# A change to a kernel

A Trainium2 kernel in raw Bass. Each change is traced through the code before it is run; then its result is given, and at the end why.

## The inputs

From the reference program:

~~~python
kernel_name = 'mk_flamingo_gated_d2_seqx_r2_4098f0'
~~~

The reference program's inputs, by name, type and shape:

~~~text
x: float32 [8, 100, 512]
ctx_1024: float32 [8, 722, 512]
mask_Bx1xSxS2_ik0: int32 [8, 1, 100, 722]
g_xattn: float32 [2]
g_ffn: float32 [2]
L0_xattn_w_q: float32 [512, 512]
L0_xattn_b_q: float32 [512]
L0_xattn_w_k: float32 [512, 512]
L0_xattn_b_k: float32 [512]
L0_xattn_w_v: float32 [512, 512]
L0_xattn_b_v: float32 [512]
L0_xattn_w_out: float32 [512, 512]
L0_xattn_b_out: float32 [512]
L0_ffn_gate_w: float32 [512, 64]
L0_ffn_shared_gate_w: float32 [512, 1]
L0_ffn_shared_gate_up_w: float32 [512, 2048]
L0_ffn_shared_down_w: float32 [1024, 512]
L0_ffn_expert_gate_up_w: float32 [64, 512, 512]
L0_ffn_expert_down_w: float32 [64, 256, 512]
L1_xattn_Wq: float32 [512, 512]
L1_xattn_bq: float32 [512]
L1_xattn_Wk: float32 [512, 512]
L1_xattn_bk: float32 [512]
L1_xattn_Wv: float32 [512, 512]
L1_xattn_bv: float32 [512]
L1_xattn_Wo: float32 [512, 512]
L1_xattn_bo: float32 [512]
L1_ffn_gate_w: float32 [512, 8]
L1_ffn_gate_b: float32 [8]
L1_ffn_sh_w1: float32 [512, 2048]
L1_ffn_sh_b1: float32 [2048]
L1_ffn_sh_w2: float32 [2048, 512]
L1_ffn_sh_b2: float32 [512]
L1_ffn_ew1: float32 [8, 512, 2048]
L1_ffn_eb1: float32 [8, 2048]
L1_ffn_ew2: float32 [8, 2048, 512]
L1_ffn_eb2: float32 [8, 512]
~~~

## The kernel

This version passes the check below. Parts that the changes do not touch are left out, as marked.

~~~python
import numpy as np
import concourse.bass as bass
from concourse import mybir
from contextlib import ExitStack
F32 = mybir.dt.float32
F32R = mybir.dt.float32r
I32 = mybir.dt.int32
U32 = mybir.dt.uint32
ALU = mybir.AluOpType
ACT = mybir.ActivationFunctionType
AX = mybir.AxisListType
P = 128
B, S, D = 8, 100, 512
SK = 722
H, DH = 16, 32
DC = D // P
HPC = P // DH
T = B * S
TH = T // 2
SEG = ((0, 512), (512, SK))
KC = -(-SK // P)
KTAIL = SK - (KC - 1) * P
NPIECE = 2 * DC + KC
E0, K0, CAP, I0, IS0 = 64, 8, 256, 256, 1024
E1, K1, I1 = 8, 2, 2048
TILES0 = (T * K0 + E0 * (P - 1)) // P // 2 * 2 + 2
TILES1 = (T * K1 + E1 * (P - 1)) // P
AHEAD0, AHEAD1 = 2, 1
SLOTS0, SLOTS1 = (TILES0 + AHEAD0) * P, (TILES1 + AHEAD1) * P
TOKEN_ROWS = T + P
MOE_ROWS = -(-TOKEN_ROWS // P) * P
MIN_PAIRS0 = K0 * (CAP // P) // 2
MIN_TILES1 = -(-T * K1 // P)
FULL = float(1 << 20)
EPS = 1e-5
PARTS = ((0, 0), (0, 1), (1, 0))
MASKED = -1.0e30
class Env:
    pass
def layer_norm(nc, env, with_rows, start_acc, loads):
    with ExitStack() as cx:
        def sb(n, s):
            return cx.enter_context(nc.sbuf_tensor(env.name(n), s, F32))
        def sem(n):
            return env.semaphore(n)
# ... lines 46 to 50 left out
        xn = env.acc if start_acc else sb("ln_xn", [S, B, D])
        pT = [cx.enter_context(nc.psum_tensor(env.name(f"ln_pT{n}"), [P, DC, S], F32)) for n in range(2)]
        stats_done, var_done, std_done, rstd_done = sem("stats_done"), sem("var_done"), sem("std_done"), sem("rstd_done")
        xn_done, turned, copied, rows_out = sem("xn_done"), sem("turned"), sem("copied"), sem("rows_out")
        with nc.Block() as block:
            @block.vector
            def _(dve):
# ... lines 58 to 67 left out
                for t in range(B):
                    dve.tensor_scalar(xn[:, t, :], x[:, t, :], mv[:, t, 0:1], rstd[:, t:t + 1],
                                      ALU.subtract, ALU.mult).then_inc(xn_done, 1)
            @block.scalar
            def _(act):
                act.wait_ge(var_done, B + 1)
                act.activation(std[:, :], stats[:, :, 0], ACT.Sqrt).then_inc(std_done, 1)
                for t in range(B):
                    act.wait_ge(turned, t + 1)
                    act.activation(xnT[:, :, t * S:(t + 1) * S], pT[t % 2][:, :, :], ACT.Copy).then_inc(copied, 1)
            @block.tensor
            def _(pe):
                for t in range(B):
# ... lines 81 to 85 left out
                    last.then_inc(turned, 1)
            @block.sync
            def _(sp):
                for dst, src, arrived in loads:
                    sp.dma_start(dst, src).then_inc(arrived, 16)
                if with_rows:
                    for t in range(B):
                        sp.wait_ge(xn_done, t + 1)
                        sp.dma_start(env.xn_rows[t * S:(t + 1) * S, :], xn[:, t, :]).then_inc(rows_out, 16)
                    sp.wait_ge(rows_out, 16 * B)
def attention(nc, env, layer, masked, w_q, b_q, w_k, b_k, w_v, b_v, w_o, b_o):
    with ExitStack() as cx:
        def sb(n, s, dt=F32):
            return cx.enter_context(nc.sbuf_tensor(env.name(n), s, dt))
        def sem(n):
            return env.semaphore(n)
        x, xnT, ident = env.x, env.xnT, env.ident
        wk = [sb(f"wk{part}", [P, DC, D], F32R) for part in ("_high", "_low")]
        wv = [sb(f"wv{part}", [P, DC, D], F32R) for part in ("_high", "_low")]
        wo = sb("wo", [P, DC, D])
        bq, bk, bv, bo = sb("bq", [P, DC]), sb("bk", [P, DC]), sb("bv", [P, DC]), sb("bo", [S, D])
        qT = sb("qT", [P, DC, T])
        q_done = sem("q_done")
        ctx = [sb(f"ctx{part}", [P, DC, SK], F32R) for part in ("_high", "_low")]
# ... lines 110 to 112 left out
        with ExitStack() as cq:
            wq, wk_raw, wv_raw = (cq.enter_context(nc.sbuf_tensor(env.name(n), [P, DC, D], F32))
# ... lines 115 to 124 left out
            w_in = env.semaphore("w_in")
            with nc.Block() as block:
                @block.sync
                def _(sp):
                    sp.dma_start(wo[:, :, :], w_o).then_inc(w_in, 16)
                    sp.dma_start(bk[:, :], b_k).then_inc(w_in, 16)
                    sp.dma_start(bv[:, :], b_v).then_inc(w_in, 16)
                    sp.dma_start(bo[:, :], b_o.broadcast_to([S, D])).then_inc(w_in, 16)
                    sp.wait_ge(w_in, 4 * 16)
# ... lines 134 to 145 left out
                def _(dve):
                    dve.wait_ge(wq_in, 32)
                    for n in range(2 * DC):
# ... lines 149 to 152 left out
                        if n in (1, 3):
                            raw_w, w = ((wk_raw, wk), (wv_raw, wv))[n // 2]
                            dve.wait_ge(high_done, n // 2 + 1)
                            dve.tensor_tensor(w[1][:, :, :], raw_w[:, :, :], w[0][:, :, :].bitcast(F32), ALU.subtract)
                        if 4 <= n < 4 + NS:
                            k0, k1 = list(SPLIT.values())[n - 4]
                            dve.wait_ge(high_ready, n - 3)
                            dve.tensor_tensor(ctx[1][:, :, k0:k1], first_raw[:, :, k0:k1],
                                              ctx[0][:, :, k0:k1].bitcast(F32), ALU.subtract).then_inc(low_ready, 1)
                @block.scalar
                def _(act):
                    for n, (raw_w, w) in enumerate(((wk_raw, wk), (wv_raw, wv))):
                        act.wait_ge(kv_in[n], 16)
                        act.activation(w[0][:, :, :], raw_w[:, :, :], ACT.Copy).then_inc(high_done, 1)
                    act.wait_ge(first_in, 16)
                    for k0, k1 in SPLIT.values():
                        act.activation(ctx[0][:, :, k0:k1], first_raw[:, :, k0:k1], ACT.Copy).then_inc(high_ready, 1)
        raw = xnT[:, :, 0:SK]
        kT = [sb(f"kT{part}", [P, DC, SK], F32R) for part in ("_high", "_low")]
        v = [sb(f"v{p}", [P, KC, D]) for p in range(2)]
        qz = [[sb(f"qz{n}{part}", [P, HPC, S], F32R) for part in ("_high", "_low")] for n in range(2)]
# ... lines 174 to 177 left out
        tmp = sb("res_tmp", [S, D])
# ... lines 179 to 182 left out
        if masked:
            zrow, zrow_done, rows_zeroed = sb("zrow", [P, D]), sem("zrow_done"), sem("rows_zeroed")
# ... lines 185 to 212 left out
        def make_piece(pe, what, b, first_batch=False):
# ... lines 214 to 220 left out
            for c in range(DC):
                for x, y in PARTS:
                    first, last_one = c == 0 and (x, y) == PARTS[0], c == DC - 1 and (x, y) == PARTS[-1]
# ... lines 224 to 238 left out
        def piece_rest(dve, what, b, p):
            pk = bank_of(what)
            if what[0] == "k":
                m, (k0, k1) = what[1], SEG[what[2]]
                dve.wait_ge(k_high, b * (2 * DC) + K_ORDER.index(what) + 1)
                dve.scalar_tensor_tensor(out=kT[1][:, m, k0:k1], in0=pk[:, 0:k1 - k0], scalar=bk[:, m:m + 1],
                                         in1=kT[0][:, m, k0:k1].bitcast(F32), op0=ALU.add, op1=ALU.subtract)\
# ... lines 246 to 250 left out
        def split_high(act, k0, k1):
            act.activation(ctx[0][:, :, k0:k1], raw[:, :, k0:k1], ACT.Copy).then_inc(high_ready, 1)
        def split_low(dve, k0, k1, n):
            dve.wait_ge(high_ready, n)
            dve.tensor_tensor(ctx[1][:, :, k0:k1], raw[:, :, k0:k1], ctx[0][:, :, k0:k1].bitcast(F32), ALU.subtract)\
                .then_inc(low_ready, 1)
# ... lines 257 to 262 left out
        with nc.Block() as block:
            @block.sync
            def _(sp):
# ... lines 266 to 271 left out
                if masked:
# ... lines 273 to 277 left out
                    sp.dma_start(env.xn_rows[T:TOKEN_ROWS, :], zrow[:, :]).then_inc(rows_zeroed, 16)
# ... lines 279 to 291 left out
            def _(pool):
                if masked:
                    pool.memset(zrow[:, :], 0.0).then_inc(zrow_done, 1)
                for p in range(2):
                    for part in range(2):
                        pool.memset(qz[p][part][:, :, :].bitcast(F32), 0.0).then_inc(zeroed, 1)
                    pool.memset(probs[p][:, SK:], 0.0).then_inc(zeroed, 1)
                pool.wait_ge(zeroed, 6)
                def serial(sem_, value):
                    pool.wait_ge(sem_, value)
                    pool.sem_inc(passed, 1)
                def prepare(b, p):
                    if masked:
                        if not isinstance(b, int):
                            pool.wait_ge(max_ready, b * H - H)
                            pool.sem_inc(passed, 1)
                        pool.wait_ge(mask_in, b * 16 + 16)
                        pool.sem_inc(passed, 1)
# ... lines 310 to 312 left out
                    for g in range(NG):
                        if not isinstance(b, int) or b * NG + g >= 2:
                            pool.wait_ge(s_mm, b * H + HPC * g - HPC)
                            pool.sem_inc(passed, 1)
                        for j in range(HPC):
                            rows = slice(j * DH, (j + 1) * DH)
                            src = qT[rows, g, b * S:(b + 1) * S] if isinstance(b, int) else qT[rows, g, bass.ds(b * S, S)]
                            n = b * (2 * H) + (2 * HPC * g + 2 * j)
                            high, low = (qz[g % 2][part][rows, j, :] for part in range(2))
                            pool.tensor_copy(high, src).then_inc(q_ready, 1)
                            serial(q_ready, n + 1)
                            pool.tensor_tensor(low, src, high.bitcast(F32), ALU.subtract).then_inc(q_ready, 1)
# ... lines 325 to 331 left out
            def _(pe):
                pe.sem_inc(pv_mm, 2)
                def scores(b, s, first_two=False):
# ... lines 335 to 340 left out
                    for k0, k1 in SEG:
                        for x, y in PARTS:
                            last = pe.matmul(ps[s % 2][0:S, k0:k1], qz[c % 2][x][:, j, :], kT[y][:, c, k0:k1],
                                             start=(x, y) == PARTS[0], stop=(x, y) == PARTS[-1])
# ... lines 345 to 396 left out
            def _(dve):
# ... lines 398 to 400 left out
                dve.sem_inc(res_done, 1)
# ... lines 402 to 409 left out
                def maximum(b, p, s):
                    if masked and s == 0:
                        dve.wait_ge(mask_ready, b + 1)
                        dve.sem_inc(passed, 1)
                    dve.wait_ge(s_mm, b * H + s + 1)
                    scores = scores_of(s)
                    if masked:
                        dve.sem_inc(passed, 1)
# ... lines 418 to 426 left out
                def body(b, p, more):
                    for step in range(2, H + 2):
# ... lines 429 to 433 left out
                        if more and step in SPLIT:
                            split_low(dve, *SPLIT[step], b * NS + NS + (list(SPLIT).index(step) + 1))
# ... lines 436 to 440 left out
                    xb = x[:, b:b + 1, :] if isinstance(b, int) else x[:, bass.ds(b, 1), :]
# ... lines 442 to 446 left out
            def _(act):
# ... lines 448 to 450 left out
                def turned(b, s):
                    act.wait_ge(pv_mm, b * NG + s // HPC + 1)
                    act.wait_ge(t_mm, b * H + s + 1)
                    g = s // HPC
                    act.activation(pTs[:, g % 2, s % HPC, :, :].rearrange("k (a c) q -> k a (c q)", a=2),
                                   pt[:, :, 0:3 * S], ACT.Copy).then_inc(t_out, 1)
# ... lines 457 to 468 left out
                turned(0, 0)
                def body(b, p, more):
                    for step in range(2, H + 2):
                        bb, _, s = at_step(b, p, step)
                        if more and step in SPLIT:
# ... lines 474 to 476 left out
                            split_high(act, *SPLIT[step])
# ... lines 478 to 483 left out
                        if step <= H or more:
                            tb, _, ts = at_step(b, p, step - 1)
                            turned(tb, ts)
                over_batches(act, body)
def dense_and_route(nc, env, layer, E, K, gate_w, gate_b, w_up, b_up, w_down, b_down):
    swiglu = layer == 0
    EX = E + 1 if swiglu else E
    FC = (IS0 if swiglu else I1) // P
    slots = SLOTS0 if swiglu else SLOTS1
    with ExitStack() as cx:
        def sb(n, s, dt=F32):
            return cx.enter_context(nc.sbuf_tensor(env.name(n), s, dt))
        def sem(n):
            return env.semaphore(n)
# ... lines 498 to 500 left out
        UPW = 2 * IS0 if swiglu else I1
        wg, hT = sb("wg", [P, DC, EX]), sb("hT", [P, FC, T])
        wu = sb("wu", [P, DC, UPW])
        wd = sb("wd", [P, 8, D])
        b1 = sb("b1", [P, FC])
        sg = [sb(f"sg{n}", [P, TH]) for n in range(2)]
        up = [sb(f"up{n}", [P, TH]) for n in range(2)]
        rowb = sb("rowb", [S, D])
        gb = sb("gb", [S, E])
        ones, before = sb("ones", [S, S]), sb("before", [S, S])
# ... lines 511 to 518 left out
        top, top_i = sb("top", [S, B, 8]), sb("top_i", [S, B, 8], U32)
        top_f = sb("top_f", [S, B, K])
        eq = sb("eq", [S, B, K, E])
        chosen, pos = sb("chosen", [S, B, E]), sb("pos", [S, B, E])
        weight = sb("weight", [S, B, K])
        posk, keep = sb("posk", [S, B, K]), sb("keep", [S, B, K])
        slot_now = [sb(f"slot_now{p}", [S, K], U32) for p in range(2)]
        entry_now = [sb(f"entry_now{p}", [S, K, 2]) for p in range(2)]
        slot_at = sb("slot_at", [S, B, K], U32)
        gate_in, up_in, small_in = sem("gate_in"), sem("up_in"), sem("small_in")
        layer_norm(nc, env, True, not swiglu, [(wg[:, :, :], gate_w, gate_in), (wu[:, :, :], w_up, up_in)] + (
            [] if swiglu else [(b1[:, :], b_up, up_in), (gb[:, :], gate_b.broadcast_to([S, E]), small_in),
                               (rowb[:, :], b_down.broadcast_to([S, D]), small_in)]))
# ... lines 532 to 538 stand in the diff
        by_level, by_tile = sb("by_level", [S, E, LV]), sb("by_tile", [1, NT, E])
        tiles, ends, base, cnt = sb("tiles", [S, E]), sb("ends", [S, E]), sb("base", [S, E]), sb("cnt", [S, E])
        full = sb("full", [S, B, E])
        texp, tcount = sb("texp", [1, NT]), sb("tcount", [1, 1])
        down_in, down2_in = sem("down_in"), sem("down2_in")
        unused_ready = sem("unused_ready")
        const_done, pool_step, table_zero = sem("const_done"), sem("pool_step"), sem("table_zero")
        logit_mm, route_step, exp_ready, exp_out = sem("logit_mm"), sem("route_step"), sem("exp_ready"), sem("exp_out")
        chosen_ready, pos_mm, slots_ready = sem("chosen_ready"), sem("pos_mm"), sem("slots_ready")
        up_mm, up_out, hidden, hidden_late = sem("up_mm"), sem("up_out"), sem("hidden"), sem("hidden_late")
        down_mm, down_out, acc_step = sem("down_mm"), sem("down_out"), sem("acc_step")
# ... lines 550 to 555 left out
        with nc.Block() as block:
            @block.sync
            def _(sp):
# ... lines 559 to 562 left out
                if NDH > 1:
                    sp.wait_ge(down_mm, B)
# ... lines 565 to 567 left out
            def _(pool):
                pool.memset(unused[:, :, 1:2], 0.0).then_inc(unused_ready, 1)
                pool.iota(unused_i[:, :], pattern=[[1, P]], base=T, channel_multiplier=0).then_inc(const_done, 1)
                pool.wait_ge(const_done, 1)
                pool.wait_ge(unused_ready, 1)
                pool.sem_inc(passed, 1)
# ... lines 574 to 585 left out
                pool.iota(tile_i[:, :], pattern=[[1, NT]], base=0, channel_multiplier=0).then_inc(const_done, 1)
                if swiglu:
                    for n in range(BY_POOL):
                        f, half = n // 2, n % 2
                        pool.wait_ge(up_out, n + 1)
                        pool.tensor_tensor(hT[:, f, half * TH:(half + 1) * TH], sg[n % 2][:, :], up[n % 2][:, :],
# ... lines 592 to 594 left out
                pool.sem_inc(passed, 1)
                def scatter(t, p):
                    tt = slice(t, t + 1) if isinstance(t, int) else bass.ds(t, 1)
# ... lines 598 to 602 left out
                    pool.sem_inc(passed, 1)
                    for k in range(K):
                        pool.indirect_dma_start(
                            out=env.slot_table[:, :], in_=entry_now[p][:, k, :], in_offset=None,
                            out_offset=bass.IndirectOffsetOnAxis(ap=slot_now[p][:, k:k + 1], axis=0))\
# ... lines 608 to 610 left out
                with pool.Fori(1, B // 2) as i:
                    for p in range(2):
                        pool.wait_ge(scattered[p], i * (16 * K))
                        pool.sem_inc(passed, 1)
# ... lines 615 to 618 left out
            def _(pe):
# ... lines 620 to 625 left out
                pe.wait_ge(up_in, 16 if swiglu else 32)
                for n in range(NP_):
# ... lines 628 to 640 left out
                    for dst, off in ((pg, 0), (pu, IS0))[:2 if swiglu else 1]:
# ... lines 642 to 644 left out
                    last.then_inc(up_mm, 1)
                pe.wait_ge(hidden if swiglu else up_out, BY_POOL if swiglu else NP_)
                if swiglu:
                    pe.wait_ge(hidden_late, NP_ - BY_POOL)
                for hf in range(NDH):
                    pe.wait_ge(down_in if hf == 0 else down2_in, 16)
                    for t in range(B):
# ... lines 652 to 657 left out
                        last.then_inc(down_mm, 1)
            @block.scalar
            def _(act):
                act.wait_ge(exp_ready, 1)
                act.activation(logit[:, :, :], logit[:, :, :], ACT.Exp).then_inc(exp_out, 1)
                if swiglu:
                    act.activation(z[:, :], z[:, :], ACT.Exp, scale=-1.0).then_inc(exp_out, 1)
                for n in range(NP_):
                    f, half = n // 2, n % 2
                    act.wait_ge(up_mm, n + 1)
                    if swiglu:
# ... lines 669 to 673 left out
                        act.activation(up[n % 2][:, :], pu[n % 2][:, 0:TH], ACT.Copy).then_inc(up_out, 1)
                    else:
                        act.activation(hT[:, f, half * TH:(half + 1) * TH], pg[n % 2][:, 0:TH], ACT.Gelu_apprx_tanh,
                                       bias=b1[:, f:f + 1]).then_inc(up_out, 1)
            @block.vector
            def _(dve):
                steps = [0]
                def link(ins):
                    steps[0] += 1
                    ins.then_inc(route_step, 1)
                    dve.wait_ge(route_step, steps[0])
                def over_experts(a):
                    return a.unsqueeze(2).broadcast_to([S, B, E])
                dve.wait_ge(logit_mm, 1)
                for q in range(2):
                    tiles4 = pl[:, q, 0:4 * EX].rearrange("s (t e) -> s t e", e=EX)
                    if swiglu:
                        dve.tensor_copy(z[:, 4 * q:4 * q + 4], tiles4[:, :, E])
                        link(dve.tensor_copy(logit[:, 4 * q:4 * q + 4, :], tiles4[:, :, 0:E]))
                    else:
                        if q == 0:
                            dve.wait_ge(small_in, 32)
                        link(dve.tensor_tensor(logit[:, 4 * q:4 * q + 4, :], tiles4,
                                               gb[:, :].unsqueeze(1).broadcast_to([S, 4, E]), ALU.add))
                link(dve.tensor_reduce(red[:, :], logit[:, :, :], AX.X, ALU.max))
                dve.tensor_tensor(logit[:, :, :], logit[:, :, :], over_experts(red[:, :]), ALU.subtract)\
                    .then_inc(exp_ready, 1)
                dve.wait_ge(exp_out, 2 if swiglu else 1)
                if swiglu:
# ... lines 703 to 716 left out
                for t in range(B):
                    link(dve.tensor_tensor(eq[:, t, :, :], iota_e[:, :].unsqueeze(1).broadcast_to([S, K, E]),
                                           top_f[:, t, :].unsqueeze(2).broadcast_to([S, K, E]), ALU.is_equal))
                    link(dve.tensor_reduce(chosen[:, t, :], eq[:, t, :, :].rearrange("s k e -> s e k"), AX.X, ALU.add))
                dve.sem_inc(chosen_ready, 1)
                link(dve.tensor_reduce(red[:, :], top[:, :, 0:K], AX.X, ALU.add))
                if not swiglu:
                    link(dve.tensor_scalar(red[:, :], red[:, :], 1e-9, None, ALU.add))
                link(dve.reciprocal(rsum[:, :], red[:, :]))
                link(dve.tensor_tensor(weight[:, :, :], top[:, :, 0:K],
                                       rsum[:, :].unsqueeze(2).broadcast_to([S, B, K]), ALU.mult))
                dve.wait_ge(pos_mm, 1)
                link(dve.tensor_copy(pos[:, :, :], ppos[:, 0:B * E].rearrange("s (t e) -> s t e", e=E)))
                if swiglu:
                    link(dve.tensor_scalar(full[:, :, :], pos[:, :, :], float(CAP), FULL, ALU.is_ge, ALU.mult))
                    link(dve.tensor_tensor(pos[:, :, :], pos[:, :, :], full[:, :, :], ALU.add))
                link(dve.tensor_copy(cnt[:, :], pcnt[:, 0:E]))
                link(dve.tensor_copy(lvl[:, :], lvl_i[:, :]))
                link(dve.tensor_tensor(by_level[:, :, :], cnt[:, :].unsqueeze(2).broadcast_to([S, E, LV]),
                                       lvl[:, :].unsqueeze(1).broadcast_to([S, E, LV]), ALU.is_gt))
                link(dve.tensor_reduce(tiles[:, :], by_level[:, :, :], AX.X, ALU.add))
                link(dve.tensor_tensor_scan(ends[:, :], ones[:, 0:E], tiles[:, :], 0.0, ALU.mult, ALU.add))
                link(dve.tensor_tensor(base[:, :], ends[:, :], tiles[:, :], ALU.subtract))
                link(dve.tensor_scalar(base[:, :], base[:, :], float(P), None, ALU.mult))
                link(dve.tensor_tensor(pos[:, :, :], pos[:, :, :],
                                       base[:, :].unsqueeze(1).broadcast_to([S, B, E]), ALU.add))
                link(dve.tensor_copy(tile_n[:, :], tile_i[:, :]))
                link(dve.tensor_tensor(by_tile[:, :, :], tile_n[:, :].unsqueeze(2).broadcast_to([1, NT, E]),
                                       ends[0:1, :].unsqueeze(1).broadcast_to([1, NT, E]), ALU.is_ge))
                link(dve.tensor_reduce(texp[:, :], by_tile[:, :, :], AX.X, ALU.add))
                link(dve.tensor_scalar(texp[:, :], texp[:, :], float(E - 1), None, ALU.min))
                link(dve.tensor_copy(env.tile_expert[:, 0:NT], texp[:, :]))
                step = 2 if swiglu else 1
                evens = tile_n[:, :].rearrange("a (n s) -> a n s", s=step)[:, :, 0]
                link(dve.tensor_scalar(texp[:, 0:NT // step], evens, ends[0:1, E - 1:E], None, ALU.is_lt))
                link(dve.tensor_reduce(tcount[:, :], texp[:, 0:NT // step], AX.X, ALU.add))
# ... lines 753 to 756 left out
                for t in range(B):
                    link(dve.tensor_tensor(eq[:, t, :, :], eq[:, t, :, :],
                                           pos[:, t, :].unsqueeze(1).broadcast_to([S, K, E]), ALU.mult))
                    link(dve.tensor_reduce(posk[:, t, :], eq[:, t, :, :], AX.X, ALU.add))
                if swiglu:
                    link(dve.tensor_scalar(keep[:, :, :], posk[:, :, :], FULL, None, ALU.is_lt))
                    link(dve.tensor_tensor(weight[:, :, :], weight[:, :, :], keep[:, :, :], ALU.mult))
                    link(dve.tensor_tensor(posk[:, :, :], posk[:, :, :], behind[:, :, :], ALU.subtract))
# ... lines 765 to 768 left out
                if swiglu:
                    for n in range(BY_POOL, NP_):
                        f, half = n // 2, n % 2
                        dve.wait_ge(up_out, n + 1)
                        dve.tensor_tensor(hT[:, f, half * TH:(half + 1) * TH], sg[n % 2][:, :], up[n % 2][:, :],
# ... lines 774 to 778 left out
                for n in range(NDH * B):
                    t = n % B
                    dve.wait_ge(down_mm, n + 1)
                    if swiglu:
# ... lines 783 to 789 left out
def slot_indices(nc, env, rows):
    with ExitStack() as cx:
        table = cx.enter_context(nc.sbuf_tensor(env.name("table"), [rows, P, 2], F32))
        pi = cx.enter_context(nc.psum_tensor(env.name("pi"), [P, 2, P], F32))
        loaded, turned, done = (env.semaphore(n) for n in ("loaded", "turned", "done"))
        with nc.Block() as block:
# ... lines 796 to 800 left out
            def _(dve):
                dve.wait_ge(turned, 1)
# ... lines 803 to 805 left out
            def _(pe):
# ... lines 807 to 809 left out
                last.then_inc(turned, 1)
def experts_swiglu(nc, env, w_gate_up, w_down):
    with ExitStack() as cx:
        def sb(n, s, dt=F32):
            return cx.enter_context(nc.sbuf_tensor(env.name(n), s, dt))
        def sem(n):
            return env.semaphore(n)
# ... lines 817 to 821 left out
        wdn = [sb(f"wdn{p}", [P, FI, D]) for p in range(2)]
        index_now = [sb(f"index_now{p}", [P, 1], U32) for p in range(2)]
        sum_at = sb("sum_at", [P, 1], U32)
        xg = [sb(f"xg{p}", [P, D]) for p in range(2)]
        xT = [sb(f"xT{p}", [P, DC, P]) for p in range(2)]
# ... lines 827 to 829 left out
        y = [sb(f"y{p}", [P, D]) for p in range(2)]
        px, ph = pb("px", [P, DC, P]), pb("ph", [P, 4, P])
        pgu = [pb(f"pgu{p}", [P, 2 * I0]) for p in range(2)]
        pd = [pb(f"pd{p}", [P, D]) for p in range(2)]
# ... lines 834 to 837 left out
        x_mm, x_ready, gu_mm, silu_done, h_ready = sem("x_mm"), sem("x_ready"), sem("gu_mm"), sem("silu_done"), sem("h_ready")
        h_mm, hT_ready, d_mm, y_ready = sem("h_mm"), sem("hT_ready"), sem("d_mm"), sem("y_ready")
        def last_pair_of(engine):
            return engine.value_load(env.tile_count[0:1, 1:2], min_val=MIN_PAIRS0 - 1, max_val=TILES0 // 2 - 1)
        def pairs_of(engine):
            return engine.value_load(env.tile_count[0:1, 0:1], min_val=MIN_PAIRS0, max_val=TILES0 // 2)
        with nc.Block() as block:
            @block.sync
            def _(sp):
                def expert_of(t):
                    at = slice(t, t + 1) if isinstance(t, int) else bass.ds(t, 1)
                    return sp.value_load(env.tile_expert[0:1, at], min_val=0, max_val=E0 - 1)
                def load_gate_up(t, p, again=True):
                    e = expert_of(t)
                    if again:
                        sp.wait_ge(gu_mm, t - 1)
                    sp.dma_start(wgu[p][:, :, :], w_gate_up[bass.ds(e, 1), :, :, :].rearrange("a p c n -> (a p) c n"))\
                        .then_inc(wgu_in[p], 16)
                def load_down(t, p, used=None):
                    e = expert_of(t)
                    if used is not None:
                        sp.wait_ge(d_mm, used)
                    sp.dma_start(wdn[p][:, :, :], w_down[bass.ds(e, 1), :, :, :].rearrange("a p c n -> (a p) c n"))\
# ... lines 861 to 876 left out
            def _(pool):
                n_pairs = pairs_of(pool)
                def fetch(t, p):
                    at = slice(t, t + 1) if isinstance(t, int) else bass.ds(t, 1)
                    pool.tensor_copy(index_now[p][:, :], env.slot_token[:, at]).then_inc(index_ready, 1)
                    pool.wait_ge(index_ready, t + 1)
                    pool.sem_inc(passed, 1)
                    pool.indirect_dma_start(
                        out=xg[p][:, :], out_offset=None, in_=env.xn_rows[:, :],
                        in_offset=bass.IndirectOffsetOnAxis(ap=index_now[p][:, 0:1], axis=0)).then_inc(x_in[p], 16)
                def fetch_next(i, p):
                    pool.wait_ge(x_mm, i * 2 + (p - 1))
                    pool.sem_inc(passed, 1)
                    pool.wait_ge(x_in[p], i * 16)
                    pool.sem_inc(passed, 1)
                    fetch(i * 2 + p, p)
                def add_rows(i, p, very_first=False):
                    t = i * 2 + p
                    at = slice(t, t + 1) if isinstance(t, int) else bass.ds(t, 1)
                    if not very_first:
                        pool.wait_ge(added, t * 16)
                        pool.sem_inc(passed, 1)
                    pool.tensor_copy(sum_at[:, :], env.slot_token[:, at]).then_inc(sum_at_ready, 1)
                    pool.wait_ge(sum_at_ready, t + 1)
                    pool.sem_inc(passed, 1)
                    pool.wait_ge(y_ready, t + 3)
                    pool.sem_inc(passed, 1)
                    pool.indirect_dma_start(
                        out=env.moe_sum[:, :], in_=y[p][:, :], in_offset=None, compute_op=ALU.add,
                        out_offset=bass.IndirectOffsetOnAxis(ap=sum_at[:, 0:1], axis=0)).then_inc(added, 16)
# ... lines 907 to 921 left out
                pool.sem_inc(passed, 1)
                for p in range(2):
                    pool.wait_ge(x_in[p], n_pairs * 16 + 16)
                    pool.sem_inc(passed, 1)
            @block.tensor
            def _(pe):
                n_pairs = pairs_of(pe)
                def rows_turned(p, arrived):
                    pe.wait_ge(x_in[p], arrived)
                    for c in range(DC):
                        last = pe.transpose(px[:, c, :], xg[p][:, c * P:(c + 1) * P], ident[:, :])
                    last.then_inc(x_mm, 1)
                def gate_up(t, i, p):
                    pe.wait_ge(wgu_in[p], i * 16 + 16)
                    pe.wait_ge(x_ready, t + 1)
                    for c in range(DC):
                        last = pe.matmul(pgu[p][:, :], xT[p][:, c, :], wgu[p][:, c, :], start=c == 0, stop=c == DC - 1)
                    last.then_inc(gu_mm, 1)
                def hidden_turned(t, p):
                    pe.wait_ge(h_ready, t + 1)
# ... lines 942 to 944 left out
                def down(t, i, p):
                    pe.wait_ge(wdn_in[p], i * 16 + 16)
                    pe.wait_ge(y_ready, t + 1)
                    pe.wait_ge(hT_ready, t + 1)
                    for f in range(FI):
                        last = pe.matmul(pd[p][:, :], hT[p][:, f, :], wdn[p][:, f, :], start=f == 0, stop=f == FI - 1)
                    last.then_inc(d_mm, 1)
                def tile(t, i, p, ib, first):
# ... lines 953 to 956 left out
                    if not first:
                        down(t - 1, ib, 1 - p)
# ... lines 959 to 965 left out
                down(n_pairs * 2 - 1, n_pairs - 1, 1)
            @block.scalar
            def _(act):
                n_pairs = pairs_of(act)
                act.sem_inc(y_ready, 2)
                def row_out(t, p, before=None):
# ... lines 972 to 974 left out
                    at = slice(t, t + 1) if isinstance(t, int) else bass.ds(t, 1)
                    act.activation(y[p][:, :], pd[p][:, :], ACT.Copy, scale=env.slot_weight[:, at]).then_inc(y_ready, 1)
# ... lines 977 to 994 left out
            def _(dve):
                n_pairs = pairs_of(dve)
                def rows_out(t, p):
                    dve.wait_ge(x_mm, t + 1)
                    dve.tensor_copy(xT[p][:, :, :], px[:, :, :]).then_inc(x_ready, 1)
                def hidden(t, p):
                    dve.wait_ge(silu_done, t + 1)
                    dve.tensor_tensor(h[p][:, :], sg[p][:, :], pgu[p][:, I0:], ALU.mult).then_inc(h_ready, 1)
                def hidden_out(t, p):
                    dve.wait_ge(h_mm, t + 1)
                    dve.tensor_copy(hT[p][:, :, :], ph[:, 0:FI, :]).then_inc(hT_ready, 1)
                def tile(t, p, first):
                    if not first:
                        hidden_out(t - 1, 1 - p)
                    rows_out(t + 1, 1 - p)
                    hidden(t, p)
                rows_out(0, 0)
# ... lines 1012 to 1016 left out
                hidden_out(n_pairs * 2 - 1, 1)
def experts_gelu(nc, env, w_chunks, b_up, b_down):
    with ExitStack() as cx:
        def sb(n, s, dt=F32):
            return cx.enter_context(nc.sbuf_tensor(env.name(n), s, dt))
        def sem(n):
            return env.semaphore(n)
        def pb(n, s):
            return cx.enter_context(nc.psum_tensor(env.name(n), s, F32))
        ident = env.ident
        NQ = I1 // 512
        FQ = 512 // P
# ... lines 1029 to 1035 stand in the diff
        px = pb("px", [P, DC, P])
        pu = [pb(f"pu{n}", [P, 512]) for n in range(2)]
        ph = [pb(f"ph{n}", [P, FQ, P]) for n in range(2)]
        pd = pb("pd", [P, D])
        w_in = [sem(f"w_in{q}") for q in range(NCH)]
# ... lines 1041 to 1054 stand in the diff
                for e in range(E1):
                    if e > 0:
                        ended = sp.value_load(env.tile_ends[0:1, e - 1:e], min_val=0, max_val=TILES1)
                    def load(dst, src, arrived, used, value):
                        if e > 0:
                            sp.wait_ge(arrived, 16 * e)
                            sp.wait_ge(used, value)
# ... lines 1062 to 1068 stand in the diff
                n_tiles = tiles_of(pool)
                def fetch(t):
                    at = slice(t, t + 1) if isinstance(t, int) else bass.ds(t, 1)
                    pool.tensor_copy(index_now[:, :], env.slot_token[:, at]).then_inc(index_ready, 1)
                    pool.wait_ge(index_ready, t + 1)
                    pool.sem_inc(passed, 1)
                    pool.indirect_dma_start(
                        out=xg[:, :], out_offset=None, in_=env.xn_rows[:, :],
                        in_offset=bass.IndirectOffsetOnAxis(ap=index_now[:, 0:1], axis=0)).then_inc(x_in, 16)
                def add_rows(t, very_first=False):
                    at = slice(t, t + 1) if isinstance(t, int) else bass.ds(t, 1)
                    if not very_first:
                        pool.wait_ge(added, t * 16)
                        pool.sem_inc(passed, 1)
                    pool.tensor_copy(sum_at[:, :], env.slot_token[:, at]).then_inc(sum_at_ready, 1)
                    pool.wait_ge(sum_at_ready, t + 1)
                    pool.sem_inc(passed, 1)
                    pool.wait_ge(y_ready, t + 2)
                    pool.sem_inc(passed, 1)
                    pool.indirect_dma_start(
                        out=env.moe_sum[:, :], in_=y[:, :], in_offset=None, compute_op=ALU.add,
                        out_offset=bass.IndirectOffsetOnAxis(ap=sum_at[:, 0:1], axis=0)).then_inc(added, 16)
                def fetch_next(t):
                    pool.wait_ge(x_mm, t)
                    pool.sem_inc(passed, 1)
                    fetch(t)
                fetch(0)
                fetch_next(1)
                fetch_next(2)
                add_rows(0, True)
                with pool.Fori(3, n_tiles + 1) as t:
                    fetch_next(t)
                    add_rows(t - 2)
                add_rows(last_tile_of(pool))
                pool.wait_ge(added, n_tiles * 16)
                pool.sem_inc(passed, 1)
# ... lines 1105 to 1111 stand in the diff
                        last = pe.transpose(px[:, c, :], xg[:, c * P:(c + 1) * P], ident[:, :])
                    last.then_inc(x_mm, 1)
                rows_turned(0)
# ... lines 1115 to 1126 stand in the diff
                            pe.wait_ge(hT_ready, t * NQ + q - 1)
                        for f in range(FQ):
                            last = pe.transpose(ph[q % 2][:, f, :], h[q % 2][:, f * P:(f + 1) * P], ident[:, :])
                        last.then_inc(h_mm, 1)
                    def down(q):
                        pe.wait_ge(w_in[NQ + q], e * 16 + 16)
                        pe.wait_ge(hT_ready, t * NQ + q + 1)
                        if q == 0:
                            pe.wait_ge(y_ready, t + 1)
# ... lines 1136 to 1174 stand in the diff
                    dve.wait_ge(h_mm, t * NQ + (q + 1))
                    dve.tensor_copy(hT[:, q * FQ:(q + 1) * FQ, :], ph[q % 2][:, :, :]).then_inc(hT_ready, 1)
                def tile(t, very_first=False):
# ... lines 1178 to 1190 stand in the diff
                        dve.wait_ge(added, t * 16)
                    at = slice(t, t + 1) if isinstance(t, int) else bass.ds(t, 1)
                    dve.tensor_scalar(y[:, :], yb[:, :], env.slot_weight[:, at], None, ALU.mult).then_inc(y_ready, 1)
                tile(0, True)
                with dve.Fori(1, n_tiles) as t:
                    tile(t)
def combine(nc, env, layer):
    with ExitStack() as cx:
        moe = cx.enter_context(nc.sbuf_tensor(env.name("moe"), [S, B, D], F32))
        sums_in = [env.semaphore(f"sums_in{t}") for t in range(B)]
        acc_done, done, out_done = env.semaphore("acc_done"), env.semaphore("done"), env.semaphore("out_done")
# ... lines 1202 to 1222 left out
def program(nc, a, out, stage=99):
    env = Env()
# ... lines 1225 to 1228 left out
    env.name = name
    held = []
    def semaphore(n):
        held.append(nc.alloc_semaphore(name(n)))
        return held[-1]
    env.semaphore = semaphore
# ... lines 1235 to 1238 left out
    env.out = out
    env.ctxT, env.mask = a["ctxT"], a["mask"]
    env.xn_rows = nc.dram_tensor("xn_rows", [TOKEN_ROWS, D], F32).ap()
    env.moe_sums = [nc.dram_tensor(f"moe_sum{l}", [MOE_ROWS, D], F32).ap() for l in range(2)]
    slot_tables = [nc.dram_tensor(f"slot_table{l}", [n, 2], F32).ap()
                   for l, n in enumerate((SLOTS0 + T * K0, SLOTS1))]
    with ExitStack() as cx:
        def sb(n, s, dt=F32):
            return cx.enter_context(nc.sbuf_tensor(n, s, dt))
        env.x, env.xnT, env.ident = sb("x", [S, B, D]), sb("xnT", [P, DC, T]), sb("ident", [P, P])
        env.gate = sb("gate", [P, 4])
        env.tile_expert, env.tile_count = sb("tile_expert", [1, TILES0], I32), sb("tile_count", [1, 2], I32)
        env.tile_ends = sb("tile_ends", [1, E0], I32)
        env.slot_token, env.slot_weight = sb("slot_token", [P, SLOTS0 // P], U32), sb("slot_weight", [P, SLOTS0 // P])
        with nc.semaphore("start_in") as start_in, nc.semaphore("ident_done") as ident_done, \
                nc.semaphore("gate_done") as gate_done, nc.Block() as block:
            @block.sync
            def _(sp):
                sp.dma_start(env.x[:, :, :], a["x"].rearrange("b s d -> s b d")).then_inc(start_in, 16)
                sp.dma_start(env.gate[:, 0:2], a["g_xattn"].broadcast_to([P, 2])).then_inc(start_in, 16)
                sp.dma_start(env.gate[:, 2:4], a["g_ffn"].broadcast_to([P, 2])).then_inc(start_in, 16)
# ... lines 1260 to 1274 left out
        if stage >= 1:
            with nc.sbuf_tensor("acc0", [S, B, D], F32) as env.acc:
# ... lines 1277 to 1285 left out
        if stage >= 3:
            with nc.sbuf_tensor("acc1", [S, B, D], F32) as env.acc:
                env.slot_table, env.moe_sum = slot_tables[1], env.moe_sums[1]
                dense_and_route(nc, env, 1, E1, K1, a["l1_gate"], a["l1_gate_b"], a["l1_up"], a["l1_up_b"],
# ... lines 1290 to 1293 left out
        if stage < 3:
            with nc.semaphore("dbg") as dbg, nc.Block() as block:
# ... lines 1296 to 1299 left out
def lay_out(i):
# ... lines 1301 to 1312 left out
    for n, m in (("wq", "w_q"), ("wk", "w_k"), ("wv", "w_v"), ("wo", "w_out")):
        o["l0_" + n] = rows(i["L0_xattn_" + m].T)
# ... lines 1315 to 1326 left out
    w1 = rows(i["L1_ffn_ew1"]).reshape(E1, P, DC, I1 // 512, 512).transpose(0, 3, 1, 2, 4)
    w2 = rows(i["L1_ffn_ew2"]).reshape(E1, P, I1 // 512, 4, D).transpose(0, 2, 1, 3, 4)
# ... lines 1329 to 1331 left out
def kernel(**inputs):
# ... lines 1333 to 1338 left out
    out = nc.dram_tensor("out", (B, S, D), F32, kind="ExternalOutput").ap()
# ... lines 1340 to 1342 left out
~~~

## The check

Each version is built for the chip and then run in the instruction-level simulator with its race detector on. The run must end, and the outputs must be finite and agree with the reference within bounds. A version can fail by a data race, a semaphore race, a deadlock, NaN or inf, wrong values, a read of memory that it has not written, or a refusal by the build. The simulator fills memory that was never written with NaN and refuses most reads of bytes that still belong to an earlier tile. The race detector takes semaphore waits and drains, with what follows from them, as order. Queue order serves between TensorE's matmuls and transposes, except in the row-tile case below; on another engine it does not order a compute instruction's write after an earlier compute instruction's read, whatever the distance. It also counts as data races, when nothing orders them, two engines on one PSUM bank and 32-partition quadrant, reads included; two matmuls from different row tiles of one tiling mode into one bank and quadrant; and two Pool instructions in which different Q7 cores both read or both write the same 16 partitions, the cores being counted from each operand's start partition. A wait on an engine's compute instruction covers its earlier compute instructions. Most reads of SBUF or PSUM bytes last written under another tensor's name are refused, padding included.

## Change 1, to the kernel above

~~~diff
--- before.py
+++ after.py
@@ -532,7 +532,7 @@
         pl = pb("pl", [S, 2, 512])
         pg, pu = [pb(f"pg{n}", [P, 512]) for n in range(2)], [pb(f"pu{n}", [P, 512]) for n in range(2)]
         ppos, pcnt = pb("ppos", [S, 512]), pb("pcnt", [S, 512])
-        NT = TILES0 if swiglu else TILES1
+        NT = TILES0 if swiglu else TILES1 + AHEAD1
         LV = CAP // P if swiglu else -(-T // P)
         lvl_i, lvl = sb("lvl_i", [S, LV], I32), sb("lvl", [S, LV])
         tile_i, tile_n = sb("tile_i", [1, NT], I32), sb("tile_n", [1, NT])
@@ -1029,7 +1029,12 @@
         NCH = 2 * NQ
         w = [sb(f"w{q}", [P, 4, 512]) for q in range(NCH)]
         b1, b2 = sb("b1", [P, I1]), sb("b2", [P, D])
-        index_now, xg, xT = sb("index_now", [P, 1], U32), sb("xg", [P, D]), sb("xT", [P, DC, P])
+        index_now, xg = sb("index_now", [P, 1], U32), sb("xg", [P, D])
+        xT = [sb(f"xT{part}", [P, DC, P], F32R) for part in ("_high", "_low")]
+        WS = (0, 1, 2, 1)
+        ws = [[sb(f"ws{n}{part}", [P, 4, 512], F32R) for part in ("_high", "_low")] for n in range(3)]
+        x_high = sem("x_high")
+        w_high, w_low = [sem(f"w_high{q}") for q in range(NQ)], [sem(f"w_low{q}") for q in range(NQ)]
         hb = [sb(f"hb{n}", [P, 512]) for n in range(2)]
         h = [sb(f"h{n}", [P, 512]) for n in range(2)]
         hT, y, yb = sb("hT", [P, I1 // P, P]), sb("y", [P, D]), sb("yb", [P, D])
@@ -1041,14 +1046,16 @@
         b1_in, b2_in, x_in, added = sem("b1_in"), sem("b2_in"), sem("x_in"), sem("added")
         sum_at, sum_at_ready, y_biased = sb("sum_at", [P, 1], U32), sem("sum_at_ready"), sem("y_biased")
         index_ready, passed = sem("index_ready"), sem("passed")
-        x_mm, x_ready, chunk_mm, biased, h_ready = sem("x_mm"), sem("x_ready"), sem("chunk_mm"), sem("biased"), sem("h_ready")
+        x_mm, x_ready, biased, h_ready = sem("x_mm"), sem("x_ready"), sem("biased"), sem("h_ready")
+        up_mm, down_mm = sem("up_mm"), sem("down_mm")
         h_mm, hT_ready, y_ready = sem("h_mm"), sem("hT_ready"), sem("y_ready")
         def last_tile_of(engine):
             return engine.value_load(env.tile_count[0:1, 1:2], min_val=MIN_TILES1 - 1, max_val=TILES1 - 1)
         def tiles_of(engine):
             return engine.value_load(env.tile_count[0:1, 0:1], min_val=MIN_TILES1, max_val=TILES1)
         def expert_of(engine, t):
-            return engine.value_load(env.tile_expert[0:1, bass.ds(t, 1)], min_val=0, max_val=E1 - 1)
+            at = slice(t, t + 1) if isinstance(t, int) else bass.ds(t, 1)
+            return engine.value_load(env.tile_expert[0:1, at], min_val=0, max_val=E1 - 1)
         with nc.Block() as block:
             @block.sync
             def _(sp):
@@ -1062,7 +1069,9 @@
                         sp.dma_start(dst, src).then_inc(arrived, 16)
                     load(b1[:, :], b_up[e:e + 1, :].broadcast_to([P, I1]), b1_in, biased, e and ended * NQ + 1)
                     for q in range(NCH):
-                        load(w[q][:, :, :], w_chunks[e, q], w_in[q], chunk_mm, e and ended * NCH + (q + 1))
+                        used, value = (w_low[q], e and ended + 1) if q < NQ else \
+                            (down_mm, e and ended * NQ + (q - NQ + 1))
+                        load(w[q][:, :, :], w_chunks[e, q], w_in[q], used, value)
                     load(b2[:, :], b_down[e:e + 1, :].broadcast_to([P, D]), b2_in, y_ready, e and ended + 1)
             @block.gpsimd
             def _(pool):
@@ -1105,7 +1114,7 @@
             @block.tensor
             def _(pe):
                 n_tiles = tiles_of(pe)
-                pe.sem_inc(chunk_mm, NCH)
+                pe.sem_inc(down_mm, NQ)
                 def rows_turned(t):
                     pe.wait_ge(x_in, t * 16 + 16)
                     for c in range(DC):
@@ -1115,12 +1124,15 @@
                 with pe.Fori(0, n_tiles) as t:
                     e = expert_of(pe, t)
                     def up(q):
-                        pe.wait_ge(w_in[q], e * 16 + 16)
+                        pe.wait_ge(w_low[q], t + 2)
                         if q >= 2:
                             pe.wait_ge(biased, t * NQ + q)
                         for c in range(DC):
-                            last = pe.matmul(pu[q % 2][:, :], xT[:, c, :], w[q][:, c, :], start=c == 0, stop=c == DC - 1)
-                        last.then_inc(chunk_mm, 1)
+                            for i, j in PARTS:
+                                last = pe.matmul(pu[q % 2][:, :], xT[i][:, c, :], ws[WS[q]][j][:, c, :],
+                                                 start=c == 0 and (i, j) == PARTS[0],
+                                                 stop=c == DC - 1 and (i, j) == PARTS[-1])
+                        last.then_inc(up_mm, 1)
                     def turned(q):
                         pe.wait_ge(h_ready, t * NQ + q + 1)
                         if q >= 2:
@@ -1136,39 +1148,78 @@
                         for f in range(FQ):
                             last = pe.matmul(pd[:, :], hT[:, q * FQ + f, :], w[NQ + q][:, f, :],
                                              start=q + f == 0, stop=(q == NQ - 1) and (f == FQ - 1))
-                        last.then_inc(chunk_mm, 1)
+                        last.then_inc(down_mm, 1)
                     pe.wait_ge(x_ready, t + 1)
                     up(0)
-                    for q in range(1, NQ):
-                        up(q)
-                        turned(q - 1)
+                    up(1)
+                    turned(0)
+                    up(2)
+                    turned(1)
+                    down(0)
+                    up(3)
+                    turned(2)
+                    down(1)
                     rows_turned(t + 1)
-                    down(0)
-                    turned(NQ - 1)
-                    for q in range(1, NQ):
-                        down(q)
+                    turned(3)
+                    down(2)
+                    down(3)
             @block.scalar
             def _(act):
                 n_tiles = tiles_of(act)
+                def split_high(t, q, e):
+                    act.wait_ge(w_in[q], e * 16 + 16)
+                    act.activation(ws[WS[q]][0][:, :, :], w[q][:, :, :], ACT.Copy).then_inc(w_high[q], 1)
+                def x_high_out(t):
+                    act.wait_ge(x_mm, t + 1)
+                    act.activation(xT[0][:, :, :], px[:, :, :], ACT.Copy).then_inc(x_high, 1)
+                e0 = expert_of(act, 0)
+                x_high_out(0)
+                for q in range(3):
+                    split_high(0, q, e0)
                 with act.Fori(0, n_tiles) as t:
-                    for q in range(NQ):
+                    e, e_next = expert_of(act, t), expert_of(act, t + 1)
+                    def gelu(q):
                         act.wait_ge(biased, t * NQ + q + 2)
                         if q >= 2:
                             act.wait_ge(h_mm, t * NQ + q - 1)
                         act.activation(h[q % 2][:, :], hb[q % 2][:, :], ACT.Gelu_apprx_tanh).then_inc(h_ready, 1)
+                    def chunk_used(q):
+                        act.wait_ge(up_mm, t * NQ + q + 1)
+                    gelu(0)
+                    gelu(1)
+                    chunk_used(1)
+                    split_high(t, 3, e)
+                    gelu(2)
+                    chunk_used(0)
+                    split_high(t + 1, 0, e_next)
+                    gelu(3)
+                    chunk_used(2)
+                    split_high(t + 1, 2, e_next)
+                    x_high_out(t + 1)
+                    chunk_used(3)
+                    split_high(t + 1, 1, e_next)
             @block.vector
             def _(dve):
                 n_tiles = tiles_of(dve)
                 dve.sem_inc(y_ready, 1)
                 dve.sem_inc(biased, 1)
-                def rows_out(t):
-                    dve.wait_ge(x_mm, t + 1)
-                    dve.tensor_copy(xT[:, :, :], px[:, :, :]).then_inc(x_ready, 1)
-                rows_out(0)
+                for q in range(NQ):
+                    dve.sem_inc(w_low[q], 1)
+                def split_low(t, q):
+                    dve.wait_ge(w_high[q], t + 1)
+                    dve.tensor_tensor(ws[WS[q]][1][:, :, :], w[q][:, :, :], ws[WS[q]][0][:, :, :].bitcast(F32),
+                                      ALU.subtract).then_inc(w_low[q], 1)
+                def x_low_out(t):
+                    dve.wait_ge(x_high, t + 1)
+                    dve.tensor_tensor(xT[1][:, :, :], px[:, :, :], xT[0][:, :, :].bitcast(F32), ALU.subtract)\
+                        .then_inc(x_ready, 1)
+                x_low_out(0)
+                for q in range(3):
+                    split_low(0, q)
                 def add_bias(t, q):
                     if q >= 2:
                         dve.wait_ge(h_ready, t * NQ + (q - 1))
-                    dve.wait_ge(chunk_mm, t * NCH + (NCH + q + 1))
+                    dve.wait_ge(up_mm, t * NQ + (q + 1))
                     dve.tensor_tensor(hb[q % 2][:, :], pu[q % 2][:, :], b1[:, q * 512:(q + 1) * 512], ALU.add)\
                         .then_inc(biased, 1)
                 def hidden_out(t, q):
@@ -1178,13 +1229,20 @@
                     e = expert_of(dve, t)
                     dve.wait_ge(b1_in, e * 16 + 16)
                     add_bias(t, 0)
-                    for q in range(1, NQ):
-                        add_bias(t, q)
-                        hidden_out(t, q - 1)
-                    rows_out(t + 1)
-                    hidden_out(t, NQ - 1)
+                    add_bias(t, 1)
+                    hidden_out(t, 0)
+                    split_low(t, 3)
+                    add_bias(t, 2)
+                    hidden_out(t, 1)
+                    split_low(t + 1, 0)
+                    add_bias(t, 3)
+                    hidden_out(t, 2)
+                    split_low(t + 1, 2)
+                    x_low_out(t + 1)
+                    hidden_out(t, 3)
+                    split_low(t + 1, 1)
                     dve.wait_ge(b2_in, e * 16 + 16)
-                    dve.wait_ge(chunk_mm, t * NCH + 2 * NCH)
+                    dve.wait_ge(down_mm, t * NQ + 2 * NQ)
                     dve.tensor_tensor(yb[:, :], pd[:, :], b2[:, :], ALU.add).then_inc(y_biased, 1)
                     dve.wait_ge(y_biased, t + 1)
                     if not very_first:
~~~

### Trace

1. The diff in order.
   - `NT` in layer 1 goes from `TILES1` to `TILES1 + AHEAD1`: `tile_i`, `tile_n`, `by_tile`, `texp`, and the columns written in `env.tile_expert`.
   - `xT` becomes a high/low F32R pair. New: `ws` (3 slots x 2 parts, 8 KiB each per partition), `x_high`, `w_high[4]`, `w_low[4]`.
   - `chunk_mm` is replaced by `up_mm` and `down_mm`; `expert_of` accepts an int.
   - SP: up chunks 0..3 are now reloaded after `w_low[q]`, down chunks 4..7 after `down_mm`.
   - PE: three products per up chunk, with `down` interleaved.
   - ACT: `split_high` and `x_high_out` are interleaved with the gelus.
   - DVE: `split_low` and `x_low_out` are interleaved with `add_bias` and `hidden_out`.

2. `NT`. `TILES1` = (1600 + 1016) // 128 = 20, so `NT` is 21, against 114 columns in `tile_expert`. For tile index 20, `by_tile` is 1 for every expert because `ends` is at most 20; the sum 8 is clipped to 7. The live-tile test `evens < ends[E-1]` gives 0 for index 20, so `tcount` does not change. `expert_of(act, t + 1)` at the last trip reads at most column 20, written by `tensor_copy(env.tile_expert[:, 0:NT], ...)`. This closes.

3. Space. In bytes per partition: `w` 65536, `ws` 49152, `b1` 8192, `b2` 2048, `xg` 2048, `xT` 4096, `hb` 4096, `h` 4096, `hT` 8192, `y` and `yb` 4096, about 151.6 thousand. The outer tensors `x` 16384, `xnT` 12800, `acc1` 16384, `ident` 512 and the small tables of about 1.7 thousand add some 47.7 thousand. The total of about 199.3 thousand lies below the roughly 208 KiB (212,992) that the Trainium skill's SBUF page gives as usable. It fits.

4. Operands. `split_high` is an ACT copy from SBUF to SBUF. `x_low_out` has one PSUM input (`px`) and one SBUF input on VectorE, within the one-PSUM-input rule. `split_low` has two SBUF inputs, both starting at partition 0. Each matmul has F32R on both sides and 512 fp32 columns, one bank. `start` is set only on the first of 12 products and the rest add. Legal.

5. Counts within one expert. `w_low[q]` starts at 1, and `split_low(t, q)` brings it to t + 2, which `up(q)` asks for. `up_mm` after `up(q)` of tile t is 4t + q + 1, as `add_bias` waits. `down_mm` starts at 4 and reaches 4t + 8 after tile t, the value DVE waits for before reading `pd`. `biased` starts at 1 and is 4t + q + 2 after `add_bias(t, q)`. These agree.

6. Does the reuse of `ws` slot 1 by chunks 1 and 3 race? `chunk_used(1)` waits `up_mm >= 4t + 2` before `split_high(t, 3, e)`, and `chunk_used(3)` precedes `split_high(t + 1, 1, e_next)`. The low half follows through `w_high`. Slots 0 and 2 have `chunk_used(0)` and `chunk_used(2)`. For `xT` and `px`, `x_high_out(t + 1)` waits `x_mm >= t + 2`, raised by `rows_turned(t + 1)` after `up(3)`; the DVE read follows `x_high`, and the next write of `px` comes after PE's `x_ready` wait. No race here.

7. One trip with the same expert, t = 0. PE: `up(0)`, `up(1)`, `turned(0)`, `up(2)`, `turned(1)`, `down(0)`. DVE: `add_bias(0,0)`, `add_bias(0,1)`, `hidden_out(0,0)`, `split_low(0,3)`, `add_bias(0,2)`, `hidden_out(0,1)`, `split_low(1,0)`. ACT reaches `split_high(0,3)` after `gelu(1)` and `up_mm >= 2`. `split_high(1,0)` needs `up_mm >= 1` and the chunk in `w[0]`, which is already there if the expert stays. The trip runs to its end.

8. What if tile t + 1 belongs to the next expert e + 1? ACT's `split_high(t + 1, 0, e_next)` runs `act.wait_ge(w_in[q], e * 16 + 16)` with the new expert, so SP must have loaded `w[0]` for it. SP issues its loads in program order, and the first for each expert is `load(b1[:, :], ..., b1_in, biased, e and ended * NQ + 1)`. The old constants fix the meaning of `ended`: `ended * NCH + (q + 1)` over a counter starting at `NCH` is the use of chunk q by tile `ended` - 1, so `ended` counts the tiles before this expert, here t + 1.

9. That wait needs `biased >= 4(t + 1) + 1`. By step 5 this value appears only after `add_bias(t, 3)`. With t = 1 as the last tile of its expert: `ended` = 2, SP waits for 9, and `add_bias(1, 2)` leaves `biased` at 4 + 2 + 2 = 8.

10. Where does DVE stand? Its order is `add_bias(t, 2)`, `hidden_out(t, 1)`, `split_low(t + 1, 0)`, `add_bias(t, 3)`. `split_low(t + 1, 0)` waits `w_high[0] >= t + 2`, raised only by ACT's `split_high(t + 1, 0, e_next)`. So DVE waits for ACT, ACT for the load of `w[0]`, SP for `biased`, and the missing increment sits behind DVE's own wait. The cycle is closed.

11. Can anything break it? `w[0]` is a single buffer with one loading queue. The load of `w[0]` itself would need only `w_low[0] >= ended + 1`, met early in the expert's last tile, but the `b1` load stands before it on SP. `biased` has no other increment than `dve.sem_inc(biased, 1)` and `add_bias`. PE cannot help: `up(3)` may complete, yet its bias add is still behind DVE's wait.

12. Does an expert change always occur? `K1` is 2, and the two choices of a token are distinct experts, so at least two experts own tiles and the tile list crosses from one to another. An empty expert between makes it worse, as its `b2` load waits `y_ready`. At the last trip `e_next` is 7, already loaded if expert 7 owns tiles. The crossing between experts is enough.

13. Weighing. Steps 2 to 7 find no earlier fault in the printed lines: space, operands, counts and buffer reuse hold. The four-party wait of steps 8 to 11 is certain on every schedule at the first crossing between experts in layer 1, before any output exists. The forecast is that the run stops there with DVE, ACT and SP waiting on each other.

Verdict before the run: it deadlocks (chance of passing: 3 in 100).

### Result

The version deadlocked.

~~~text
DeadlockException: Deadlock detected!
simulate(): machine quiescent with 7 timeline(s) still parked — deadlock:
  Core 0: ACT waits for SP, SP waits for DVE, DVE waits for ACT.
  The program has branches, so an instruction said to be still to come may never run.
  Core 0: ACT is stuck at I-13582 (Activation, kernel.py:1171): w_in0_484 (Sem188) is 16 and must be >= 32. SP I-12871 (DMACopy, kernel.py:1069) would add 16, but comes 2 instructions after I-12866, where SP is stuck; 6 more instructions would add to it.
  Core 0: SP is stuck at I-12866 (DMACopy, kernel.py:1069): biased_503 (Sem206) is 8 and must be >= 9. DVE I-13698 (TensorTensor, kernel.py:1223) adds 1 on each pass of its loop, and DVE is stuck in that loop at I-13719; 3 more instructions would add to it.
  Core 0: DVE is stuck at I-13719 (TensorTensor, kernel.py:1210): w_high0_463 (Sem180) is 2 and must be >= 3. ACT I-13582 (Activation, kernel.py:1171) adds 1 on each pass of its loop, and ACT is stuck in that loop at I-13582.
  Core 0: PE is stuck at I-13470 (EventSemaphore, just before kernel.py:1141): h_ready_504 (Sem207) is 7 and must be >= 8. ACT I-13557 (Activation, kernel.py:1185) adds 1 on each pass of its loop, and ACT is stuck in that loop at I-13582; 3 more instructions would add to it.
  Core 0: PL is stuck at I-13284 (EventSemaphore, just before kernel.py:1097): y_ready_509 (Sem212) is 2 and must be >= 3. DVE I-13744 (TensorScalarPtr, kernel.py:1251) would add 1, but comes 12 instructions after I-13719, where DVE is stuck.
~~~

## Trying a fix

Steps 8 to 11 found this fault. ACT at `w_in0` 16 of 32, SP at `biased` 8 of 9 and DVE at `w_high0` 2 of 3 form the cycle. A repair must let SP load the next expert's up chunks before its `b1`, whose guard for the old buffer must stay.

~~~diff
--- before.py
+++ after.py
@@ -1068,6 +1068,7 @@
                             sp.wait_ge(used, value)
                         sp.dma_start(dst, src).then_inc(arrived, 16)
-                    load(b1[:, :], b_up[e:e + 1, :].broadcast_to([P, I1]), b1_in, biased, e and ended * NQ + 1)
                     for q in range(NCH):
+                        if q == NQ:
+                            load(b1[:, :], b_up[e:e + 1, :].broadcast_to([P, I1]), b1_in, biased, e and ended * NQ + 1)
                         used, value = (w_low[q], e and ended + 1) if q < NQ else \
                             (down_mm, e and ended * NQ + (q - NQ + 1))
~~~

The four up loads wait only for `w_low[q] >= ended + 1`, all met before DVE reaches `split_low(t + 1, 0)`. `add_bias(t, 3)` then runs and releases `b1`; the down chunks and `b2` wait on tile t alone. Counts and space stay as they were. An expert with no tiles would still deadlock at its `b1` wait, which 1600 pairs over eight experts make improbable. A race or a value error hidden until now is the remaining risk. Chance of passing: 88 in 100.

The patched version passed the check.

The run confirms, in the simulator and not on a chip, that the new order cures the fault; chunk prefetch stays. "wait only for `w_low[q] >= ended + 1`" omits `sp.wait_ge(arrived, 16 * e)`. "An expert with no tiles would still deadlock" is too wide: a leading one, or expert 7 alone, does not. One between experts that own tiles does, and so does expert 6 when expert 7 is empty too. "A repair must let SP load" is too strict: `split_low(t + 1, 0)` placed after `add_bias(t, 3)` on DVE would break this cycle too. The loads of such an expert remain to mend, since the old kernel did not have this deadlock.

## Why change 1 failed

Deciding rule, from the code and the message: a wait for the next expert's chunk is met only after SP has passed every wait that stands before that chunk's load in its program.

In the earlier kernel the `b1` load also came first, but neither ACT nor DVE waited for next-tile weights inside the current trip.

A chip would hang too: these are the program's own semaphore waits, and the Trainium skill's page on debugging hangs lists unsatisfiable waits as a cause.

The trace in hindsight. The forecast of the trace was right; steps 8 to 10 decided it.

Step 11 is false in "met early in the expert's last tile": with t = 1 as that tile, `w_low[0]` >= 3 is reached by `split_low(1, 0)` in the trip before. Its "need only" also omits `sp.wait_ge(arrived, 16 * e)`, already met there.

Step 13 is false in "four-party wait": the cycle has three members, ACT, SP and DVE.

Step 4 is too wide in "Each matmul has F32R on both sides": that and the 12 products hold for `up` only, while `down` still multiplies `hT` and `w`, both F32. This has no part in the deadlock.

Step 12 takes distinct choices per token, though the lines filling `top_i` are left out; the message confirms a crossing to expert 1. Its empty expert between two others is a second hazard, which the patched version keeps: the `b1` load of that expert waits for `add_bias(t, 3)`, and the next expert's `w[0]` comes after it on SP.

To carry over. When a change moves work for the next tile into the current trip, check each load that its engine's wait depends on and every wait ahead of that load on the issuing queue, at the trip where the expert changes and also where an expert without tiles lies between.
